# A change to a kernel

A Trainium2 kernel in Tile for eight cores. Each change is traced through the code before it is run; then its result is given, and at the end why.

## The inputs

From the reference program:

~~~python
kernel_name = 'mk_adj_resnorm_d4_adj_r2_ae16e1'
~~~

The reference program's inputs, by name, type and shape, before any split over the cores:

~~~text
x: bfloat16 [16, 512, 128]
adj: bfloat16 [512, 512]
L0_gnn_alpha_train: bfloat16 [512]
L0_gnn_w: bfloat16 [128, 128]
L0_gnn_d: bfloat16 [128]
L0_gnn_fc_in_w: bfloat16 [128, 128]
L0_gnn_fc_in_b: bfloat16 [128]
L1_gnn_W1: bfloat16 [256, 128]
L1_gnn_b1: bfloat16 [256]
L1_gnn_g1: bfloat16 [256]
L1_gnn_be1: bfloat16 [256]
L1_gnn_W2: bfloat16 [128, 256]
L1_gnn_b2: bfloat16 [128]
L1_gnn_g2: bfloat16 [128]
L1_gnn_be2: bfloat16 [128]
L2_gnn_W: bfloat16 [128, 384]
L3_gnn_W: bfloat16 [128, 128]
L3_gnn_a: bfloat16 [256, 1]
~~~

## The kernel

This version passes the check below.

~~~python
from math import comb
import concourse.bass as bass
from concourse import mybir
F32 = mybir.dt.float32
BF = mybir.dt.bfloat16
AF = mybir.ActivationFunctionType
ALU = mybir.AluOpType
AX = mybir.AxisListType
ET = mybir.EngineType
GROUPS = [list(range(8))]
DT = 0.125
EPS = 1e-5
def input_shard_spec():
    return {"x": (("core_a", "core_b", "hbm"), None, None)}
def kernel(tc, ins, outs):
    nc = tc.nc
    out = outs[0]
    x, adj = ins["x"], ins["adj"]
    V, S, P, T, D = nc.vector, nc.scalar, nc.gpsimd, nc.tensor, nc.sync
    with (
        tc.tile_pool(name="sb", bufs=1) as sb,
        tc.tile_pool(name="wk", bufs=2) as wk,
        tc.tile_pool(name="ps", bufs=1, space=bass.MemoryType.PSUM) as ps,
    ):
        ms = tc.manual_schedule(engines={ET.PE, ET.Activation, ET.DVE})
        ms.__enter__()
        def bank(tag, shape, dt=F32):
            return ps.tile(shape, dt, name="p" + tag, tag=tag)
        def blk(tile_, t, u):
            return tile_[:, t].rearrange("p (q u) -> p q u", u=4)[:, :, u]
        idf = sb.tile([128, 128], F32, name="idf")
        P.memset(idf[:], 0.0)
        P.affine_select(out=idf[:], in_=idf[:], compare_op=ALU.not_equal, fill=1.0, base=0,
                        pattern=[[-1, 128]], channel_multiplier=1)
        vv = sb.tile([128, 4, 128], BF, name="vv")
        bpad = sb.tile([128, 3, 128], BF, name="bpad")
        ctab = sb.tile([128, 8, 9], F32, name="ctab")
        va = sb.tile([128, 2, 4, 4, 33], BF, name="va")
        wh = sb.tile([128, 2, 4, 129], BF, name="wh")
        P.memset(ctab[:], 0.0)
        for k in range(8):
            for p in range(8 - k):
                P.memset(ctab[:, k, p:p + 1], DT * comb(k + p, k) + (1.0 if k == 0 and p == 0 else 0.0))
            P.memset(ctab[:, k, 8:9], float(comb(8, k)))
        P.memset(vv[:], 0.0)
        P.memset(vv[:, :, 0:1], 1.0)
        P.memset(bpad[:], 0.0)
        P.memset(va[:, :, :, :, 32:33], 1.0)
        P.memset(wh[:, :, :, 128:129], 1.0)
        A_sb = sb.tile([128, 4, 512], BF, name="A_sb")
        x_sb = sb.tile([128, 2, 4, 128], BF, name="x_sb")
        w_sb = sb.tile([128, 128], BF, name="w_sb")
        fc_sb = sb.tile([128, 128], BF, name="fc_sb")
        al_sb = sb.tile([128, 4], BF, name="al_sb")
        d_sb = sb.tile([128, 1], F32, name="d_sb")
        d_bf = sb.tile([128, 1], BF, name="d_bf")
        fb_sb = sb.tile([128, 1], BF, name="fb_sb")
        W1_sb = sb.tile([128, 2, 128], BF, name="W1_sb")
        W2_sb = sb.tile([128, 256], BF, name="W2_sb")
        gb_bf = sb.tile([128, 6], BF, name="gb_bf")
        qkv_sb = sb.tile([128, 384], BF, name="qkv_sb")
        W3_sb = sb.tile([128, 128], BF, name="W3_sb")
        a3_sb = sb.tile([128, 2], BF, name="a3_sb")
        adjv = adj.rearrange("(p t) j -> p t j", t=4)
        D.dma_start(out=w_sb[:], in_=ins["L0_gnn_w"][:, :])
        S.dma_start(out=al_sb[:], in_=ins["L0_gnn_alpha_train"].rearrange("(p t) -> p t", t=4))
        S.dma_start(out=d_bf[:], in_=ins["L0_gnn_d"].rearrange("(p o) -> p o", o=1))
        D.dma_start(out=A_sb[:, 0:2], in_=adjv[:, 0:2])
        S.dma_start(out=A_sb[:, 2:4], in_=adjv[:, 2:4])
        D.dma_start(out=fc_sb[:], in_=ins["L0_gnn_fc_in_w"][:, :])
        D.dma_start(out=x_sb[:], in_=x.rearrange("b (p t) d -> p b t d", t=4))
        D.dma_start(out=fb_sb[:], in_=ins["L0_gnn_fc_in_b"].rearrange("(p o) -> p o", o=1))
        D.dma_start(out=W1_sb[:], in_=ins["L1_gnn_W1"].rearrange("(f p) d -> p f d", p=128))
        D.dma_start(out=W2_sb[:], in_=ins["L1_gnn_W2"][:, :])
        D.dma_start(out=W3_sb[:], in_=ins["L3_gnn_W"][:, :])
        D.dma_start(out=qkv_sb[:], in_=ins["L2_gnn_W"][:, :])
        D.dma_start(out=gb_bf[:, 0:2], in_=ins["L1_gnn_g1"].rearrange("(f p) -> p f", p=128))
        D.dma_start(out=gb_bf[:, 2:4], in_=ins["L1_gnn_be1"].rearrange("(f p) -> p f", p=128))
        D.dma_start(out=gb_bf[:, 4:5], in_=ins["L1_gnn_g2"].rearrange("(p o) -> p o", o=1))
        D.dma_start(out=gb_bf[:, 5:6], in_=ins["L1_gnn_be2"].rearrange("(p o) -> p o", o=1))
        D.dma_start(out=a3_sb[:], in_=ins["L3_gnn_a"].rearrange("(c p) o -> p (c o)", p=128))
        S.preload_act_table_set("natural_log_exp_and_others")
        def gather(dst, src, pattern="R p f -> S p R f"):
            with tc.collective(replica_groups=GROUPS, shared_outs=[dst], sems=1) as cc:
                inc = cc.remote_dma_broadcast_einops(dst, src, remote_sem=cc.sems[0], repeat=pattern)
                cc.wait_inc(cc.sems[0], inc, acquire=[dst])
        def mm(o, lhsT, rhs, start, stop):
            T.matmul(o, lhsT=lhsT, rhs=rhs, start=start, stop=stop, skip_group_check=True)
        def warm(dst, n, cols=512):
            for _ in range(n):
                T.matmul(dst[:, 0:cols], lhsT=zw[:, 0:128], rhs=zw[:, 0:cols], start=True, stop=True)
        def gather(dst, src, pattern="R p f -> S p R f"):
            with tc.collective(replica_groups=GROUPS, shared_outs=[dst], sems=1) as cc:
                inc = cc.remote_dma_broadcast_einops(dst, src, remote_sem=cc.sems[0], repeat=pattern)
                cc.wait_inc(cc.sems[0], inc, acquire=[dst])
        def mm(o, lhsT, rhs, start, stop):
            T.matmul(o, lhsT=lhsT, rhs=rhs, start=start, stop=stop, skip_group_check=True)
        def warm(dst, n, cols=512):
            for _ in range(n):
                T.matmul(dst[:, 0:cols], lhsT=zw[:, 0:128], rhs=zw[:, 0:cols], start=True, stop=True)
        pid = nc.vector.partition_id()
        zw = sb.tile([128, 512], BF, name="zw")
        V.memset(zw[:], 0.0)
        pwc = bank("A2", [128, 2, 512])
        warm(pwc[:, 0], 6)
        ones = sb.tile([128, 128], BF, name="ones")
        V.memset(ones[:], 1.0)
        eps = sb.tile([128, 1], F32, name="eps")
        V.memset(eps[:], EPS)
        idb = sb.tile([128, 128], BF, name="idb")
        V.tensor_copy(out=idb[:], in_=idf[:])
        F = sb.tile([128, 7, 128], F32, name="F")
        Rb = sb.tile([128, 9, 128], BF, name="Rb")
        cen = Rb[:, 8]
        V.tensor_scalar(out=F[:, 0], in0=idf[:], scalar1=-1.0 / 128, scalar2=None, op0=ALU.add)
        V.tensor_copy(out=cen, in_=F[:, 0])
        i875 = sb.tile([128, 128], F32, name="i875")
        V.tensor_scalar(out=i875[:], in0=idf[:], scalar1=1.0 - DT, scalar2=None, op0=ALU.mult)
        s_c = sb.tile([128, 4], F32, name="s_c")
        ns_c = sb.tile([128, 4], F32, name="ns_c")
        S.activation(out=s_c[:], in_=al_sb[:], func=AF.Exp, scale=-1.0)
        V.tensor_scalar(out=s_c[:], in0=s_c[:], scalar1=1.0, scalar2=2.0 / DT, op0=ALU.add, op1=ALU.mult)
        V.reciprocal(out=s_c[:], in_=s_c[:])
        V.tensor_scalar(out=ns_c[:], in0=s_c[:], scalar1=-1.0, scalar2=None, op0=ALU.mult)
        V.tensor_scalar(out=d_sb[:], in0=d_bf[:], scalar1=0.0, scalar2=1.0, op0=ALU.max, op1=ALU.min)
        wT = sb.tile([128, 128], F32, name="wT")
        wdT = sb.tile([128, 128], F32, name="wdT")
        pw = bank("s0", [128, 128], BF)
        T.transpose(pw[:], w_sb[:], idb[:])
        warm(pwc[:, 0], 2)
        V.tensor_copy(out=wT[:], in_=pw[:])
        V.tensor_scalar(out=wdT[:], in0=pw[:], scalar1=d_sb[:], scalar2=DT, op0=ALU.mult, op1=ALU.mult)
        W1f = sb.tile([128, 128], F32, name="W1f")
        mm(pwc[:, 1, 0:128], wT[:], wdT[:], True, False)
        mm(pwc[:, 1, 0:128], idf[:], i875[:], False, True)
        M_sb = sb.tile([128, 4, 512], BF, name="M_sb")
        MT = sb.tile([128, 4, 512], BF, name="MT")
        AT = sb.tile([128, 4, 512], BF, name="AT")
        pat = bank("A1", [128, 4, 4, 128], BF)
        pm0 = bank("A0", [128, 2, 4, 256], BF)
        pmt = [bank("s0", [128, 4, 128], BF)[:], bank("s1", [128, 4, 128], BF)[:], pm0[:, 0, :, 0:128], pm0[:, 1, :, 0:128]]
        def mscale(t, eng):
            if eng == "v":
                V.tensor_scalar(out=M_sb[:, t], in0=A_sb[:, t], scalar1=s_c[:, t:t + 1], scalar2=None, op0=ALU.mult)
            else:
                S.activation(out=M_sb[:, t], in_=A_sb[:, t], func=AF.Copy, scale=s_c[:, t:t + 1])
        def mdiag(t):
            dg = blk(M_sb, t, t)
            V.scalar_tensor_tensor(out=dg, in0=idb[:], scalar=ns_c[:, t:t + 1], in1=dg, op0=ALU.mult, op1=ALU.add)
        def atr(t):
            for mt in range(4):
                T.transpose(pat[:, t, mt], blk(A_sb, t, mt), idb[:])
        def mtr(t):
            for mt in range(4):
                T.transpose(pmt[t][:, mt], blk(M_sb, t, mt), idb[:])
        def mtev(t, eng):
            eng(out=MT[:, :, t * 128:(t + 1) * 128], in_=pmt[t])
        mscale(3, "s")
        S.copy(out=W1f[:], in_=pwc[:, 1, 0:128])
        for t in range(3):
            mscale(t, "v")
            mdiag(t)
        mdiag(3)
        atr(0)
        mtr(0)
        atr(1)
        mm(pwc[:, 0, 0:128], W1f[:], F[:, 0], True, False)
        mm(pwc[:, 0, 128:256], W1f[:], W1f[:], False, True)
        mtr(1)
        atr(2)
        mtr(2)
        atr(3)
        mtr(3)
        mtev(0, S.copy)
        mtev(1, S.copy)
        S.copy(out=F[:, 1:3], in_=pwc[:, 0, 0:256].rearrange("p (a b) -> p a b", a=2))
        mtev(2, V.tensor_copy)
        mtev(3, V.tensor_copy)
        mtb = sb.tile([128, 4, 64], BF, name="mtb")
        V.tensor_copy(out=mtb[:], in_=MT[:, :, bass.ds(pid * 64, 64)])
        mm(pwc[:, 1, 0:384], F[:, 2], F[:, 0:3], True, True)
        S.copy(out=F[:, 3:6], in_=pwc[:, 1, 0:384].rearrange("p (a b) -> p a b", a=3))
        ck = sb.tile([128, 9], F32, name="ck")
        V.tensor_copy(out=ck[:], in_=ctab[:, bass.ds(pid, 1), :].rearrange("p a c -> p (a c)"))
        cidk = sb.tile([128, 8, 128], BF, name="cidk")
        for p in range(8):
            V.tensor_scalar(out=cidk[:, p], in0=idb[:], scalar1=ck[:, p:p + 1], scalar2=None, op0=ALU.mult)
        c2 = sb.tile([128, 4, 64], BF, name="c2")
        c3 = sb.tile([128, 4, 64], BF, name="c3")
        c2all = sb.tile([128, 8, 256], BF, name="c2all")
        c3all = sb.tile([128, 4, 8, 64], BF, name="c3all")
        xT = sb.tile([128, 2, 4, 128], BF, name="xT")
        def mpow(src, dst, tag):
            pc = bank(tag, [128, 4, 64])
            for mt in range(4):
                for kt in range(4):
                    mm(pc[:, mt], blk(M_sb, kt, mt), src[:, kt], kt == 0, kt == 3)
            V.tensor_copy(out=dst[:], in_=pc[:])
        mpow(mtb, c2, "s0")
        gather(c2all[:], c2[:].rearrange("p a b -> p (a b)"))
        px = bank("s1", [128, 2, 4, 128], BF)
        for b in range(2):
            for t in range(4):
                T.transpose(px[:, b, t], x_sb[:, b, t], idb[:])
        V.tensor_copy(out=xT[:], in_=px[:])
        mm(pwc[:, 0, 0:256], F[:, 5], F[:, 0:2], True, False)
        mm(pwc[:, 0, 256:512], F[:, 5], F[:, 3:5], False, True)
        S.copy(out=F[:, 6], in_=pwc[:, 0, 0:128])
        for p, sl in ((1, 1), (2, 3), (3, 4)):
            V.tensor_copy(out=Rb[:, 8 - p], in_=F[:, sl])
        mpow(c2, c3, "s1")
        gather(c3all[:], c3[:], "R p m c -> S p m R c")
        M2T = c2all[:].rearrange("p r (m c) -> p r m c", m=4)
        M3T = c3all[:].rearrange("p m r c -> p m (r c)")
        mm(pwc[:, 1, 0:128], F[:, 5], F[:, 6], True, True)
        for q in range(4):
            (S.copy if q % 2 else V.tensor_copy)(out=Rb[:, 4 - q], in_=pwc[:, 0, q * 128:(q + 1) * 128])
        V.tensor_copy(out=Rb[:, 0], in_=pwc[:, 1, 0:128])
        fck = sb.tile([128, 128], BF, name="fck")
        fbk = sb.tile([128, 1], BF, name="fbk")
        rsel = sb.tile([128, 128], BF, name="rsel")
        V.tensor_scalar(out=fck[:], in0=fc_sb[:], scalar1=ck[:, 8:9], scalar2=None, op0=ALU.mult)
        V.tensor_scalar(out=fbk[:], in0=fb_sb[:], scalar1=ck[:, 8:9], scalar2=None, op0=ALU.mult)
        V.tensor_copy(out=rsel[:], in_=Rb[:, bass.ds(pid, 1), :].rearrange("p a c -> p (a c)"))
        MxT = sb.tile([128, 2, 4, 128], BF, name="MxT")
        M2xT = sb.tile([128, 2, 4, 128], BF, name="M2xT")
        def mx(b):
            pm = bank("s%d" % b, [128, 512])
            for mt in range(4):
                mm(pm[:], x_sb[:, b, mt], MT[:, mt], mt == 0, mt == 3)
            S.copy(out=MxT[:, b].rearrange("p a b -> p (a b)"), in_=pm[:])
        mx(0)
        pg = bank("A0", [128, 2, 512])
        for p in range(8):
            mm(pg[:, 0, 0:128], cidk[:, p], Rb[:, 8 - p], p == 0, False)
        mm(pg[:, 0, 0:128], fck[:], rsel[:], False, False)
        mm(pg[:, 0, 128:129], rsel[:], fbk[:], False, True)
        mm(pg[:, 1, 0:128], fc_sb[:], cen, True, False)
        mm(pg[:, 1, 128:129], cen, fb_sb[:], False, True)
        gk = sb.tile([128, 130], BF, name="gk")
        g8 = sb.tile([128, 130], BF, name="g8")
        gall = sb.tile([128, 8, 130], BF, name="gall")
        V.tensor_copy(out=gk[:, 0:129], in_=pg[:, 0, 0:129])
        V.memset(gk[:, 129:130], 0.0)
        gather(gall[:], gk[:])
        V.tensor_copy(out=g8[:, 0:129], in_=pg[:, 1, 0:129])
        mx(1)
        for t in range(4):
            S.copy(out=AT[:, :, t * 128:(t + 1) * 128], in_=pat[:, t])
        rsum = sb.tile([128, 4], F32, name="rsum")
        dgs = sb.tile([128, 4], F32, name="dgs")
        junk = sb.tile([128, 4, 128], F32, name="junk")
        for t in range(4):
            V.tensor_reduce(out=rsum[:, t:t + 1], in_=A_sb[:, t], axis=AX.X, op=ALU.add)
            P.tensor_tensor(out=junk[:, t], in0=blk(A_sb, t, t), in1=idf[:], op=ALU.mult)
        V.scalar_tensor_tensor(out=vv[:, :, 1], in0=rsum[:], scalar=-1.0, in1=s_c[:], op0=ALU.add, op1=ALU.mult)
        for b in range(2):
            pm = bank("s%d" % b, [128, 512])
            for mt in range(4):
                mm(pm[:], x_sb[:, b, mt], M2T[:, :, mt], mt == 0, mt == 3)
            if b:
                V.tensor_copy(out=M2xT[:, b].rearrange("p a b -> p (a b)"), in_=pm[:])
            else:
                S.copy(out=M2xT[:, b].rearrange("p a b -> p (a b)"), in_=pm[:])
        pv_ = bank("A0", [128, 2, 512])
        for t in range(4):
            for mt in range(4):
                mm(pv_[:, 0, t:t + 1], MT[:, mt, t * 128:(t + 1) * 128], vv[:, mt, 1:2], mt == 0, mt == 3)
        for mt in range(4):
            for kt in range(4):
                mm(pv_[:, 1, mt:mt + 1], blk(A_sb, kt, mt), ones[:, 0:1], kt == 0, kt == 3)
        V.tensor_copy(out=vv[:, :, 2], in_=pv_[:, 0, 0:4])
        V.tensor_reduce(out=dgs[:], in_=junk[:], axis=AX.X, op=ALU.add)
        V.tensor_tensor(out=dgs[:], in0=rsum[:], in1=dgs[:], op=ALU.subtract)
        dinv = sb.tile([128, 4], F32, name="dinv")
        V.tensor_tensor(out=dinv[:], in0=pv_[:, 1, 0:4], in1=dgs[:], op=ALU.add)
        S.activation(out=dinv[:], in_=dinv[:], func=AF.Ln, bias=1.0)
        S.activation(out=dinv[:], in_=dinv[:], func=AF.Exp, scale=-0.5)
        vT = sb.tile([128, 4, 128], BF, name="vT")
        beta = sb.tile([128, 3, 128], BF, name="beta")
        for i in range(2):
            V.tensor_copy(out=bpad[:, i, 0:3], in_=gall[:, 3 * i:3 * i + 3, 128])
        V.tensor_copy(out=bpad[:, 2, 0:2], in_=gall[:, 6:8, 128])
        V.tensor_copy(out=bpad[:, 2, 2:3], in_=g8[:, 128:129])
        pvt = bank("s0", [128, 7, 128], BF)
        for t in range(4):
            T.transpose(pvt[:, t], vv[:, t], idb[:])
        pqs = {}
        def qpart(i, r, lt, first=False, last=False):
            k = 3 * i + r
            g = g8[:, 0:128] if k == 8 else gall[:, k, 0:128]
            for t in range(4):
                for b in range(2):
                    mm(pqs[i][:, t, b], lt[:, b, t], g, first and b == 0 and t % 2 == 0,
                       last and b == 1 and t % 2 == 1)
        def qbias(i):
            for t in range(4):
                mm(pqs[i][:, t], vT[:, t], beta[:, i].unsqueeze(1).to_broadcast([128, 2, 128]), False, False)
        def m3y(i, Y):
            for t in range(4):
                for mt in range(4):
                    mm(pqs[i][:, t], M3T[:, mt, t * 128:(t + 1) * 128], Y[:, mt], False, mt == 3 and t % 2 == 1)
        def yev(i):
            Y = wk.tile([128, 4, 2, 128], BF, name="Y", tag="Y")
            V.tensor_copy(out=Y[:, 0:2], in_=pqs[i][:, 0:2])
            S.copy(out=Y[:, 2:4], in_=pqs[i][:, 2:4])
            return Y
        pqs[2] = bank("A2", [128, 4, 2, 128])
        qpart(2, 2, M2xT, first=True)
        for i in range(3):
            T.transpose(pvt[:, 4 + i], bpad[:, i], idb[:])
        V.tensor_copy(out=vT[:], in_=pvt[:, 0:4])
        S.copy(out=beta[:], in_=pvt[:, 4:7])
        qpart(2, 0, xT)
        qpart(2, 1, MxT)
        for t in range(4):
            mm(pqs[2][:, t], vT[:, t], beta[:, 2].unsqueeze(1).to_broadcast([128, 2, 128]), False, t % 2 == 1)
        Y = yev(2)
        pqs[1] = bank("A1", [128, 4, 2, 128])
        qpart(1, 0, xT, first=True)
        qpart(1, 1, MxT)
        qbias(1)
        qpart(1, 2, M2xT)
        mkT = sb.tile([128, 4, 512], BF, name="mkT")
        dgd = sb.tile([128, 4, 128], BF, name="dgd")
        for t in range(4):
            V.tensor_scalar(out=dgd[:, t], in0=idb[:], scalar1=dinv[:, t:t + 1], scalar2=None, op0=ALU.mult)
        pdb = bank("s1", [128, 512])
        mm(pdb[:], ones[:], dgd[:], True, True)
        dbc = sb.tile([128, 512], BF, name="dbc")
        S.copy(out=dbc[:], in_=pdb[:])
        m3y(1, Y)
        AhT = sb.tile([128, 4, 512], BF, name="AhT")
        def ahat(mt):
            V.tensor_scalar(out=mkT[:, mt], in0=AT[:, mt], scalar1=0.0, scalar2=None, op0=ALU.not_equal)
            dg = AT[:, mt, mt * 128:(mt + 1) * 128]
            V.tensor_tensor(out=dg, in0=dg, in1=idb[:], op=ALU.add)
            V.scalar_tensor_tensor(out=AhT[:, mt], in0=AT[:, mt], scalar=dinv[:, mt:mt + 1], in1=dbc[:], op0=ALU.mult, op1=ALU.mult)
        ahat(0)
        Y = yev(1)
        pqs[0] = bank("A0", [128, 4, 2, 128])
        qpart(0, 1, MxT, first=True)
        qpart(0, 2, M2xT)
        qpart(0, 0, xT)
        qbias(0)
        for mt in range(1, 4):
            ahat(mt)
        m3y(0, Y)
        z0 = pqs[0]
        nmk = sb.tile([128, 4, 512], BF, name="nmk")
        for mt in range(4):
            P.tensor_scalar(out=nmk[:, mt], in0=mkT[:, mt], scalar1=-1.0, scalar2=1e30, op0=ALU.add, op1=ALU.mult)
        W1T = sb.tile([128, 2, 128], BF, name="W1T")
        W2T = sb.tile([128, 2, 128], BF, name="W2T")
        W3T = sb.tile([128, 128], BF, name="W3T")
        pt = bank("s0", [128, 5, 128], BF)
        for f in range(2):
            T.transpose(pt[:, f], W1_sb[:, f], idb[:])
            T.transpose(pt[:, 2 + f], W2_sb[:, f * 128:(f + 1) * 128], idb[:])
        T.transpose(pt[:, 4], W3_sb[:], idb[:])
        pdum = bank("A1", [128, 512])
        warm(pdum, 12)
        def stats_v(z, rs):
            n = len(z)
            st = wk.tile([128, n, 6], F32, name="lst", tag="lst%d" % n)
            mv = wk.tile([128, n, 2], F32, name="lmv", tag="lmv%d" % n)
            for t in range(n):
                V.bn_stats(out=st[:, t], in_=z[t])
            for t in range(n):
                V.bn_aggr(out=mv[:, t], in_=st[:, t])
            return mv
        def rstd(rs, var, scale=1.0):
            S.activation(out=rs, in_=var, func=AF.Ln, bias=eps[:], scale=scale)
            S.activation(out=rs, in_=rs, func=AF.Exp, scale=-0.5)
        def stats_s(z):
            n = len(z)
            sq = wk.tile([128, n], F32, name="lsq", tag="lsq%d" % n)
            jk = wk.tile([128, n, 128], BF, name="ljk", tag="ljk%d" % n)
            for t in range(n):
                S.activation(out=jk[:, t], in_=z[t], func=AF.Square, accum_out=sq[:, t:t + 1])
            return sq
        x1 = sb.tile([128, 2, 4, 128], BF, name="x1")
        rsA = wk.tile([128, 4], F32, name="rsA", tag="rsA")
        rsB = wk.tile([128, 4], F32, name="rsB", tag="rsB")
        mvA = stats_v([z0[:, t, b] for t in (0, 1) for b in (0, 1)], rsA)
        sqB = stats_s([z0[:, t, b] for t in (2, 3) for b in (0, 1)])
        rstd(rsA[:], mvA[:, :, 1])
        rstd(rsB[:], sqB[:], 1.0 / 128)
        for rs_, t0 in ((rsA, 0), (rsB, 2)):
            V.tensor_tensor(out=x1[:, :, t0:t0 + 2].rearrange("p b t d -> p t b d"), in0=z0[:, t0:t0 + 2],
                            in1=rs_[:].rearrange("p (t b) -> p t b", b=2).unsqueeze(3).to_broadcast([128, 2, 2, 128]), op=ALU.mult)
        S.copy(out=W1T[:], in_=pt[:, 0:2])
        S.copy(out=W2T[:], in_=pt[:, 2:4])
        S.copy(out=W3T[:], in_=pt[:, 4])
        gb = sb.tile([128, 6], F32, name="gb")
        aggT = sb.tile([128, 2, 512], BF, name="aggT")
        hps = [bank("A%d" % (f + 1), [128, 2, 512]) for f in range(2)]
        st1 = sb.tile([128, 2, 2, 6], F32, name="st1")
        def agg(b):
            pm = bank("s%d" % b, [128, 512])
            for mt in range(4):
                mm(pm[:], x1[:, b, mt], AhT[:, mt], mt == 0, mt == 3)
            S.copy(out=aggT[:, b], in_=pm[:])
        def hid(b):
            for f in range(2):
                mm(hps[f][:, b], W1T[:, f], aggT[:, b], True, True)
                V.bn_stats(out=st1[:, f, b], in_=hps[f][:, b])
        agg(0)
        agg(1)
        hid(0)
        hid(1)
        st1a = sb.tile([128, 8, 24], F32, name="st1a")
        gather(st1a[:], st1[:].rearrange("p a b c -> p (a b c)"))
        W3e = sb.tile([128, 129], BF, name="W3e")
        wa1 = sb.tile([128, 128], BF, name="wa1")
        pwa = bank("s1", [128, 132])
        mm(pwa[:, 0:128], W3T[:], cen, True, False)
        mm(pwa[:, 128:130], W3T[:], a3_sb[:], False, True)
        V.tensor_copy(out=W3e[:, 0:128], in_=pwa[:, 0:128])
        V.tensor_copy(out=W3e[:, 128:129], in_=pwa[:, 129:130])
        V.tensor_copy(out=wa1[:], in_=pwa[:, 128:129].to_broadcast([128, 128]))
        V.tensor_copy(out=gb[:], in_=gb_bf[:])
        pdum = bank("s0", [128, 512])
        warm(pdum, 10)
        mv1 = sb.tile([128, 2, 2], F32, name="mv1")
        st1c = sb.tile([128, 2, 8, 12], F32, name="st1c")
        V.tensor_copy(out=st1c[:].rearrange("p f r c -> p r f c"), in_=st1a[:].rearrange("p r (f c) -> p r f c", f=2))
        for f in range(2):
            V.bn_aggr(out=mv1[:, f], in_=st1c[:, f].rearrange("p r c -> p (r c)"))
        rs1 = sb.tile([128, 2], F32, name="rs1")
        sc1 = sb.tile([128, 2], F32, name="sc1")
        nsh1 = sb.tile([128, 2], F32, name="nsh1")
        sh1 = sb.tile([128, 1], F32, name="sh1")
        rstd(rs1[:], mv1[:, :, 1])
        V.tensor_tensor(out=sc1[:], in0=rs1[:], in1=gb[:, 0:2], op=ALU.mult)
        V.tensor_tensor(out=nsh1[:], in0=sc1[:], in1=mv1[:, :, 0], op=ALU.mult)
        V.tensor_tensor(out=sh1[:], in0=gb[:, 2:3], in1=nsh1[:, 0:1], op=ALU.subtract)
        V.tensor_tensor(out=nsh1[:, 1:2], in0=nsh1[:, 1:2], in1=gb[:, 3:4], op=ALU.subtract)
        h_sb = sb.tile([128, 2, 2, 512], BF, name="h_sb")
        po = bank("A0", [128, 2, 512])
        st2 = sb.tile([128, 2, 6], F32, name="st2")
        oT = sb.tile([128, 2, 512], BF, name="oT")
        for b in range(2):
            S.activation(out=h_sb[:, 0, b], in_=hps[0][:, b], func=AF.Relu, scale=sc1[:, 0:1], bias=sh1[:])
            V.tensor_scalar(out=h_sb[:, 1, b], in0=hps[1][:, b], scalar1=sc1[:, 1:2], scalar2=nsh1[:, 1:2], op0=ALU.mult, op1=ALU.max)
        warm(pdum, 4)
        for b in range(2):
            for f in range(2):
                mm(po[:, b], W2T[:, f], h_sb[:, f, b], f == 0, f == 1)
        for b in range(2):
            V.bn_stats(out=st2[:, b], in_=po[:, b])
            S.copy(out=oT[:, b], in_=po[:, b])
        st2a = sb.tile([128, 8, 12], F32, name="st2a")
        gather(st2a[:], st2[:].rearrange("p a b -> p (a b)"))
        pz = bank("A2", [128, 2, 2, 2, 128])
        for h in range(2):
            for b in range(2):
                mm(pz[:, h, b], idb[:], x1[:, b, 2 * h:2 * h + 2], b == 0, False)
        warm(pdum, 8)
        mv2 = sb.tile([128, 2], F32, name="mv2")
        V.bn_aggr(out=mv2[:], in_=st2a[:].rearrange("p r c -> p (r c)"))
        rs2 = sb.tile([128, 1], F32, name="rs2")
        sc2 = sb.tile([128, 1], F32, name="sc2")
        sh2 = sb.tile([128, 1], F32, name="sh2")
        rstd(rs2[:], mv2[:, 1:2])
        csc = sb.tile([128, 128], BF, name="csc")
        csh = sb.tile([128, 128], BF, name="csh")
        V.tensor_tensor(out=sc2[:], in0=rs2[:], in1=gb[:, 4:5], op=ALU.mult)
        V.tensor_scalar(out=csc[:], in0=cen, scalar1=sc2[:], scalar2=None, op0=ALU.mult)
        V.tensor_tensor(out=sh2[:], in0=sc2[:], in1=mv2[:, 0:1], op=ALU.mult)
        V.tensor_tensor(out=sh2[:], in0=gb[:, 5:6], in1=sh2[:], op=ALU.subtract)
        V.tensor_scalar(out=csh[:], in0=cen, scalar1=sh2[:], scalar2=None, op0=ALU.mult)
        x2 = sb.tile([128, 2, 4, 128], BF, name="x2")
        for b in range(2):
            for h in range(2):
                for t in range(2):
                    mm(pz[:, h, b, t], oT[:, b, (2 * h + t) * 128:(2 * h + t + 1) * 128], csc[:], False, False)
        for h in range(2):
            mm(pz[:, h], ones[:], csh[:].unsqueeze(1).unsqueeze(1).to_broadcast([128, 2, 2, 128]), False, True)
        x2T = sb.tile([128, 2, 4, 128], BF, name="x2T")
        qT = sb.tile([128, 2, 512], BF, name="qT")
        kT = sb.tile([128, 2, 512], BF, name="kT")
        z2 = sb.tile([128, 2, 4, 128], F32, name="z2")
        x3 = sb.tile([128, 2, 4, 128], BF, name="x3")
        x3T = sb.tile([128, 2, 4, 128], BF, name="x3T")
        z3 = sb.tile([128, 2, 4, 128], F32, name="z3")
        x4 = sb.tile([128, 2, 4, 128], BF, name="x4")
        outv = out.rearrange("(r b) (p t) d -> b p r t d", b=2, t=4)
        rs_l = sb.tile([128, 2, 2, 2], F32, name="rs_l")
        pdum = bank("s1", [128, 512])
        warm(pdum, 12)
        for b in range(2):
            mvA = stats_v([pz[:, 0, b, t] for t in range(2)], None)
            sqB = stats_s([pz[:, 1, b, t] for t in range(2)])
            S.activation(out=rs_l[:, 1, b], in_=sqB[:], func=AF.Ln, bias=eps[:], scale=1.0 / 128)
            S.activation(out=rs_l[:, 0, b], in_=mvA[:, :, 1], func=AF.Ln, bias=eps[:])
            S.activation(out=rs_l[:, :, b], in_=rs_l[:, :, b], func=AF.Exp, scale=-0.5)
        def x2_apply(b):
            V.tensor_tensor(out=x2[:, b].rearrange("p (h t) d -> p h t d", h=2), in0=pz[:, :, b],
                            in1=rs_l[:, :, b].unsqueeze(3).to_broadcast([128, 2, 2, 128]), op=ALU.mult)
        def x2_tr(b, tag):
            pt = bank(tag, [128, 4, 128], BF)
            for t in range(4):
                T.transpose(pt[:, t], x2[:, b, t], idb[:])
            V.tensor_copy(out=x2T[:, b], in_=pt[:])
        def proj_kq(b, dst, off, tag, eng):
            pm = bank(tag, [128, 512])
            mm(pm[:], qkv_sb[:, off:off + 128], x2T[:, b], True, True)
            (S.copy if eng == "s" else V.tensor_copy)(out=dst[:, b], in_=pm[:])
        def proj_v(b, tag):
            pm = bank(tag, [128, 4, 128])
            for t in range(4):
                mm(pm[:, t], x2T[:, b, t], qkv_sb[:, 256:384], t == 0, t == 3)
            V.tensor_copy(out=va[:, b, :, :, 0:32], in_=pm[:].rearrange("p t (h e) -> p t h e", h=4))
        chunks = [(b, ih, hp, jp) for b in range(2) for ih in range(2) for hp in range(2) for jp in range(2)]
        pscs, pvs, pexs, PTs = {}, {}, {}, {}
        def scores(n):
            b, ih, hp, jp = chunks[n]
            psc = pscs[n] = bank("A%d" % (n % 2), [128, 2, 2, 256])
            mm(psc[:, 0], idb[:], nmk[:, 2 * jp:2 * jp + 2, ih * 256:(ih + 1) * 256], True, False)
            mm(psc[:, 1, 0], idb[:], nmk[:, 2 * jp, ih * 256:(ih + 1) * 256], True, False)
            for j in range(2):
                for h in range(2):
                    r0 = 64 * hp + 32 * h
                    jt = 2 * jp + j
                    mm(psc[:, h, j], kT[r0:r0 + 32, b, jt * 128:(jt + 1) * 128], qT[r0:r0 + 32, b, ih * 256:(ih + 1) * 256], False, j == 1)
        def exps(n):
            pexs[n] = wk.tile([128, 2, 2, 256], BF, name="pex", tag="pex", bufs=4)
            S.activation(out=pexs[n][:], in_=pscs[n][:], func=AF.Exp, scale=float(1.0 / 32 ** 0.5))
        def masks(n):
            b, ih, hp, jp = chunks[n]
            PTs[n] = pexs[n]
            V.tensor_tensor(out=pexs[n][:, 1, 1], in0=pexs[n][:, 1, 1], in1=mkT[:, 2 * jp + 1, ih * 256:(ih + 1) * 256], op=ALU.mult)
        def pv_mm(n):
            b, ih, hp, jp = chunks[n]
            if hp == 0 and jp == 0:
                pvs[(b, ih)] = bank("s0", [128, 2, 4, 33])
            pv = pvs[(b, ih)]
            for j in range(2):
                for t in range(2):
                    for h in range(2):
                        mm(pv[:, t, 2 * hp + h], PTs[n][:, h, j, t * 128:(t + 1) * 128], va[:, b, 2 * jp + j, 2 * hp + h],
                           hp == 0 and jp == 0 and j == 0 and t == 0 and h == 0, hp == 1 and jp == 1 and j == 1 and t == 1 and h == 1)
        mv2s = {}
        def z2_fin(b, ih):
            pv = pvs[(b, ih)]
            rec = wk.tile([128, 2, 4, 1], F32, name="rec", tag="rec")
            V.reciprocal(out=rec[:], in_=pv[:, :, :, 32:33])
            zs = z2[:, b, 2 * ih:2 * ih + 2]
            V.tensor_tensor(out=zs.rearrange("p t (h e) -> p t h e", h=4), in0=pv[:, :, :, 0:32], in1=rec[:].to_broadcast([128, 2, 4, 32]), op=ALU.mult)
            V.tensor_tensor(out=zs, in0=zs, in1=x2[:, b, 2 * ih:2 * ih + 2], op=ALU.add)
        def z2_stats(b, ih):
            mv2s[(b, ih)] = stats_v([z2[:, b, 2 * ih + t] for t in range(2)], None)
        rs2s = {}
        def z2_rstd(b, ih):
            rs2s[(b, ih)] = wk.tile([128, 2], F32, name="rs2_", tag="rs2_")
            rstd(rs2s[(b, ih)][:], mv2s[(b, ih)][:, :, 1])
        def x3_apply(b, ih):
            mv, rs_ = mv2s[(b, ih)], rs2s[(b, ih)]
            for t in range(2):
                V.tensor_scalar(out=x3[:, b, 2 * ih + t], in0=z2[:, b, 2 * ih + t], scalar1=mv[:, t, 0:1], scalar2=rs_[:, t:t + 1],
                                op0=ALU.subtract, op1=ALU.mult)
        r1 = [sb.tile([128, 512], BF, name="r1_%d" % b) for b in range(2)]
        e2 = sb.tile([128, 2, 4], F32, name="e2")
        f2 = sb.tile([128, 2, 4], F32, name="f2")
        pus, ps1s, pws = {}, {}, {}
        def x3_tr(b, ih, tag):
            pt = bank(tag, [128, 2, 128], BF)
            for t in range(2):
                T.transpose(pt[:, t], x3[:, b, 2 * ih + t], idb[:])
            V.tensor_copy(out=x3T[:, b, 2 * ih:2 * ih + 2], in_=pt[:])
        def l3_s1(b, ih, tag):
            ps1s[(b, ih)] = bank(tag, [128, 256])
            mm(ps1s[(b, ih)][:], wa1[:], x3T[:, b, 2 * ih:2 * ih + 2], True, True)
        def l3_r1(b, ih):
            S.activation(out=r1[b][:, ih * 256:(ih + 1) * 256], in_=ps1s[(b, ih)][:], func=AF.Exp, scale=0.8)
        def l3_wh(b, ih, tag):
            pws[(b, ih)] = bank(tag, [128, 2, 129])
            for t in range(2):
                mm(pws[(b, ih)][:, t], x3T[:, b, 2 * ih + t], W3e[:], t == 0, t == 1)
        def l3_ef(b, ih):
            S.activation(out=e2[:, b, 2 * ih:2 * ih + 2], in_=pws[(b, ih)][:, :, 128], func=AF.Exp)
            S.activation(out=f2[:, b, 2 * ih:2 * ih + 2], in_=pws[(b, ih)][:, :, 128], func=AF.Exp, scale=0.2)
        def l3_whev(b, ih, eng):
            (S.copy if eng == "s" else V.tensor_copy)(out=wh[:, b, 2 * ih:2 * ih + 2, 0:128], in_=pws[(b, ih)][:, :, 0:128])
        started = set()
        gms = {}
        def l3_gmv(b, jt, c0, c1):
            gt = wk.tile([128, 512], BF, name="gt", tag="gt")
            gm = gms[(b, jt, c0)] = sb.tile([128, 512], BF, name="gm%d%d%d" % (b, jt, c0))
            V.tensor_scalar(out=gt[:, c0:c1], in0=r1[b][:, c0:c1], scalar1=e2[:, b, jt:jt + 1], scalar2=f2[:, b, jt:jt + 1], op0=ALU.mult, op1=ALU.max)
            V.tensor_tensor(out=gm[:, c0:c1], in0=gt[:, c0:c1], in1=mkT[:, jt, c0:c1], op=ALU.mult)
        def l3_gmp(b, jt, c0, c1, last=False):
            gm = gms[(b, jt, c0)]
            if b not in pus:
                pus[b] = bank("A2", [128, 4, 256])
            for t in range(c0 // 128, c1 // 128):
                first = (b, t // 2) not in started
                started.add((b, t // 2))
                mm(pus[b][:, t, 0:129], gm[:, t * 128:(t + 1) * 128], wh[:, b, jt], first, (last or (b == 1 and jt == 3 and t < 2)) and t % 2 == 1)
        def l3_gm(b, jt, c0, c1, last=False):
            l3_gmv(b, jt, c0, c1)
            l3_gmp(b, jt, c0, c1, last)
        sq3 = {}
        rs3 = {}
        def l3_z(b, ih):
            pu = pus[b]
            rec = wk.tile([128, 2, 1], F32, name="rec3", tag="rec3")
            V.reciprocal(out=rec[:], in_=pu[:, 2 * ih:2 * ih + 2, 128:129])
            for t in range(2):
                V.scalar_tensor_tensor(out=z3[:, b, 2 * ih + t], in0=pu[:, 2 * ih + t, 0:128], scalar=rec[:, t], in1=x3[:, b, 2 * ih + t], op0=ALU.mult, op1=ALU.add)
        def l3_rstd(b, ih):
            rs3[(b, ih)] = wk.tile([128, 2], F32, name="rs3_", tag="rs3_")
            sq = stats_s([z3[:, b, 2 * ih + t] for t in range(2)])
            rstd(rs3[(b, ih)][:], sq[:], 1.0 / 128)
        def l3_out(b, ih):
            s_ = slice(2 * ih, 2 * ih + 2)
            V.tensor_tensor(out=x4[:, b, s_], in0=z3[:, b, s_], in1=rs3[(b, ih)][:].unsqueeze(2).to_broadcast([128, 2, 128]), op=ALU.mult)
            allx = sb.tile([128, 8, 256], BF, name="allx%d%d" % (b, ih))
            gather(allx[:], x4[:, b, s_].rearrange("p a b -> p (a b)"))
            av = allx[:].rearrange("p r (t d) -> p r t d", t=2)
            D.dma_start(out=outv[b, :, 0:4, s_], in_=av[:, 0:4])
            D.dma_start(out=outv[b, :, 4:8, s_], in_=av[:, 4:8])
        ms.__exit__(None, None, None)
        x2_apply(0)
        x2_tr(0, "s1")
        proj_kq(0, kT, 128, "s0", "s")
        proj_kq(0, qT, 0, "s1", "v")
        proj_v(0, "s1")
        def row_norm(b, ih):
            with tc.high_priority():
                z2_fin(b, ih)
                z2_stats(b, ih)
                z2_rstd(b, ih)
                x3_apply(b, ih)
        def hi(f, *a):
            def g():
                with tc.high_priority():
                    f(*a)
            return g
        def l3_pre(b, ih):
            x3_tr(b, ih, "s1")
            l3_s1(b, ih, "s1")
            l3_r1(b, ih)
            l3_wh(b, ih, "s1")
            l3_ef(b, ih)
            l3_whev(b, ih, "s" if b else "v")
        def l3_rest(b):
            for jt in range(4):
                l3_gm(b, jt, 0, 512, jt == 3)
            for ih in range(2):
                l3_z(b, ih)
                l3_rstd(b, ih)
                l3_out(b, ih)
        def chunk(n):
            scores(n)
            exps(n)
            masks(n)
            pv_mm(n)
        for n in range(4):
            chunk(n)
            if n == 1:
                x2_apply(1)
                x2_tr(1, "s1")
                proj_kq(1, kT, 128, "s1", "v")
                proj_kq(1, qT, 0, "s1", "v")
                proj_v(1, "s1")
        row_norm(0, 0)
        for n in range(4, 8):
            chunk(n)
        with tc.high_priority():
            l3_pre(0, 0)
            row_norm(0, 1)
            l3_pre(0, 1)
            l3_rest(0)
        for n in range(8, 12):
            chunk(n)
        row_norm(1, 0)
        for n in range(12, 16):
            chunk(n)
        l3_pre(1, 0)
        row_norm(1, 1)
        l3_pre(1, 1)
        l3_rest(1)
~~~

## The check

Each version is built for the chip and then run in the instruction-level simulator with its race detector on. The run must end, and the outputs must be finite and agree with the reference within bounds. A version can fail by a data race, a semaphore race, a deadlock, NaN or inf, wrong values, a read of memory that it has not written, or a refusal by the build. The simulator fills memory that was never written with NaN and refuses most reads of bytes that still belong to an earlier tile. Tile gives a tile its slot at its first write; tiles of one tag take their slots in the order in which the code first writes them, while other ready work may be reordered; a deadlock over slots is found when the kernel is built.

## Change 1, to the kernel above

~~~diff
--- before.py
+++ after.py
@@ -353,11 +353,13 @@
         W1T = sb.tile([128, 2, 128], BF, name="W1T")
         W2T = sb.tile([128, 2, 128], BF, name="W2T")
         W3T = sb.tile([128, 128], BF, name="W3T")
-        pt = bank("s0", [128, 5, 128], BF)
+        pt = bank("s0", [128, 7, 128], BF)
         for f in range(2):
             T.transpose(pt[:, f], W1_sb[:, f], idb[:])
             T.transpose(pt[:, 2 + f], W2_sb[:, f * 128:(f + 1) * 128], idb[:])
         T.transpose(pt[:, 4], W3_sb[:], idb[:])
+        for i in range(2):
+            T.transpose(pt[:, 5 + i], qkv_sb[:, i * 128:(i + 1) * 128], idb[:])
         pdum = bank("A1", [128, 512])
         warm(pdum, 12)
         def stats_v(z, rs):
@@ -392,6 +394,9 @@
         S.copy(out=W1T[:], in_=pt[:, 0:2])
         S.copy(out=W2T[:], in_=pt[:, 2:4])
         S.copy(out=W3T[:], in_=pt[:, 4])
+        qkT = sb.tile([128, 2, 128], BF, name="qkT")
+        S.copy(out=qkT[:], in_=pt[:, 5:7])
+        mh = sb.tile([128, 4, 128], BF, name="mh")
         gb = sb.tile([128, 6], F32, name="gb")
         aggT = sb.tile([128, 2, 512], BF, name="aggT")
         hps = [bank("A%d" % (f + 1), [128, 2, 512]) for f in range(2)]
@@ -420,7 +425,11 @@
         V.tensor_copy(out=W3e[:, 128:129], in_=pwa[:, 129:130])
         V.tensor_copy(out=wa1[:], in_=pwa[:, 128:129].to_broadcast([128, 128]))
         V.tensor_copy(out=gb[:], in_=gb_bf[:])
-        pdum = bank("s0", [128, 512])
+        pmh = bank("s0", [128, 4, 128])
+        for h in range(4):
+            mm(pmh[:, h], qkT[32 * h:32 * h + 32, 0], qkT[32 * h:32 * h + 32, 1], h == 0, h == 3)
+        S.copy(out=mh[:], in_=pmh[:])
+        pdum = bank("s1", [128, 512])
         warm(pdum, 10)
         mv1 = sb.tile([128, 2, 2], F32, name="mv1")
         st1c = sb.tile([128, 2, 8, 12], F32, name="st1c")
@@ -478,8 +487,7 @@
         for h in range(2):
             mm(pz[:, h], ones[:], csh[:].unsqueeze(1).unsqueeze(1).to_broadcast([128, 2, 2, 128]), False, True)
         x2T = sb.tile([128, 2, 4, 128], BF, name="x2T")
-        qT = sb.tile([128, 2, 512], BF, name="qT")
-        kT = sb.tile([128, 2, 512], BF, name="kT")
+        yT = sb.tile([128, 2, 4, 512], BF, name="yT")
         z2 = sb.tile([128, 2, 4, 128], F32, name="z2")
         x3 = sb.tile([128, 2, 4, 128], BF, name="x3")
         x3T = sb.tile([128, 2, 4, 128], BF, name="x3T")
@@ -503,10 +511,10 @@
             for t in range(4):
                 T.transpose(pt[:, t], x2[:, b, t], idb[:])
             V.tensor_copy(out=x2T[:, b], in_=pt[:])
-        def proj_kq(b, dst, off, tag, eng):
+        def proj_y(b, h, tag, eng):
             pm = bank(tag, [128, 512])
-            mm(pm[:], qkv_sb[:, off:off + 128], x2T[:, b], True, True)
-            (S.copy if eng == "s" else V.tensor_copy)(out=dst[:, b], in_=pm[:])
+            mm(pm[:], mh[:, h], x2T[:, b], True, True)
+            (S.copy if eng == "s" else V.tensor_copy)(out=yT[:, b, h], in_=pm[:])
         def proj_v(b, tag):
             pm = bank(tag, [128, 4, 128])
             for t in range(4):
@@ -518,19 +526,16 @@
             b, ih, hp, jp = chunks[n]
             psc = pscs[n] = bank("A%d" % (n % 2), [128, 2, 2, 256])
             mm(psc[:, 0], idb[:], nmk[:, 2 * jp:2 * jp + 2, ih * 256:(ih + 1) * 256], True, False)
-            mm(psc[:, 1, 0], idb[:], nmk[:, 2 * jp, ih * 256:(ih + 1) * 256], True, False)
             for j in range(2):
                 for h in range(2):
-                    r0 = 64 * hp + 32 * h
-                    jt = 2 * jp + j
-                    mm(psc[:, h, j], kT[r0:r0 + 32, b, jt * 128:(jt + 1) * 128], qT[r0:r0 + 32, b, ih * 256:(ih + 1) * 256], False, j == 1)
+                    mm(psc[:, h, j], x2T[:, b, 2 * jp + j], yT[:, b, 2 * hp + h, ih * 256:(ih + 1) * 256], h == 1 and j == 0, j == 1)
         def exps(n):
             pexs[n] = wk.tile([128, 2, 2, 256], BF, name="pex", tag="pex", bufs=4)
             S.activation(out=pexs[n][:], in_=pscs[n][:], func=AF.Exp, scale=float(1.0 / 32 ** 0.5))
         def masks(n):
             b, ih, hp, jp = chunks[n]
             PTs[n] = pexs[n]
-            V.tensor_tensor(out=pexs[n][:, 1, 1], in0=pexs[n][:, 1, 1], in1=mkT[:, 2 * jp + 1, ih * 256:(ih + 1) * 256], op=ALU.mult)
+            V.tensor_tensor(out=pexs[n][:, 1], in0=pexs[n][:, 1], in1=mkT[:, 2 * jp:2 * jp + 2, ih * 256:(ih + 1) * 256], op=ALU.mult)
         def pv_mm(n):
             b, ih, hp, jp = chunks[n]
             if hp == 0 and jp == 0:
@@ -624,8 +629,8 @@
         ms.__exit__(None, None, None)
         x2_apply(0)
         x2_tr(0, "s1")
-        proj_kq(0, kT, 128, "s0", "s")
-        proj_kq(0, qT, 0, "s1", "v")
+        proj_y(0, 0, "s0", "s")
+        proj_y(0, 1, "s1", "v")
         proj_v(0, "s1")
         def row_norm(b, ih):
             with tc.high_priority():
@@ -662,9 +667,12 @@
             if n == 1:
                 x2_apply(1)
                 x2_tr(1, "s1")
-                proj_kq(1, kT, 128, "s1", "v")
-                proj_kq(1, qT, 0, "s1", "v")
+                for h in range(4):
+                    proj_y(1, h, "s1", "v")
                 proj_v(1, "s1")
+            if n == 0:
+                proj_y(0, 2, "s1", "s")
+                proj_y(0, 3, "s1", "v")
         row_norm(0, 0)
         for n in range(4, 8):
             chunk(n)
~~~

### Trace

1. Hunks in order.
 - `pt` on tag s0 grows from 5 to 7 blocks, and two transposes of `qkv_sb` are added.
 - `qkT` (SBUF, 512 B per partition) is copied from `pt[:, 5:7]`, and `mh` (1024 B) is declared.
 - `pmh` on s0 gets four matmuls over partition slices of `qkT`, `S.copy` writes `mh`, and `pdum` moves from s0 to s1.
 - `yT` [128,2,4,512] replaces `qT` and `kT`.
 - `proj_y` replaces `proj_kq`.
 - `scores` loses the mask matmul for `psc[:, 1, 0]` and contracts over 128 rows of `x2T` and `yT`.
 - `masks` covers `pexs[n][:, 1]` for both j.
 - The call sites become `proj_y` for heads 0 and 1, then heads 2 and 3 after chunk 0, and four heads for batch 1 after chunk 1.

2. `pt` space. 7 × 128 × 2 B = 1792 B, inside one 2048 B bank. `qkv_sb[:, i * 128:(i + 1) * 128]` for i = 0, 1 covers columns 0..255, the Q and K weights, which are loaded by `D.dma_start(out=qkv_sb[:], ...)`. The transposes write bf16 with unit step and even runs, so each element lands in place. `S.copy(out=qkT[:], in_=pt[:, 5:7])` reads exactly the blocks written.

3. Algebra. `qkT[e, 0, a]` is Wq[a, e] and `qkT[e, 1, c]` is Wk[c, e]. Since a matmul gives `lhsT.T @ rhs`, `pmh[a, h, c]` is the sum over the 32 e of head h of Wq[a, e]·Wk[c, e]. In `proj_y`, `mh[:, h]` as lhsT gives y[c, i] = Σ_a mh[a, c]·x2T[a, i]. In `scores`, lhsT `x2T[:, b, 2 * jp + j]` gives [j, i] = Σ_c x_j[c]·y[c, i] = k_j·q_i. That is the former product with the same orientation. Rounding moves from q and k to `mh` and y, of similar relative size.

4. `scores` start flags. `psc` is two banks, h picking one. Bank 0: `mm(psc[:, 0], idb[:], nmk...)` starts, then j = 0 and j = 1 add onto it. Bank 1: at j = 0, h = 1 the flag `h == 1 and j == 0` is true, so the whole bank's bits clear and columns 0..255 are written. At j = 1, h = 1 start is False on clear bits, so columns 256..511 are overwritten. No stale sum enters. For n = 0, 7 and 15 the pattern is identical, and `exps` reads all 1024 columns, all written.

5. Masking. Head h = 1 now has no additive mask. `pexs[n][:, 1]` is [128, 2, 256] and `mkT[:, 2 * jp:2 * jp + 2, ih * 256:(ih + 1) * 256]` is [128, 2, 256]. Multiplying exp by 0 or 1 does what adding about -1e30 did, and the former [1, 1] quarter already went through exp without the additive mask. The denominator comes from the ones column in `va`, after the mask.

6. `yT` readers. Chunks 0 and 1 have hp = 0 and read heads 0 and 1, written before the loop. Chunk 2 has hp = 1 and reads heads 2 and 3, written by `proj_y(0, 2, ...)` and `proj_y(0, 3, ...)` after chunk 0. Batch 1 starts at chunk 8, with all heads written after chunk 1. Every read has its writer earlier in the code.

7. Slots. On s0: `pt`, then `pm` of `agg(0)`, then `pmh`, then `proj_y(0, 0)`. `pmh` waits for the `aggT` copy, which stands earlier in ScalarE's order. On s1: `pwa`, then `pdum` through `warm(pdum, 8)`, then the next `pdum`. No s1 tile is first written between `pdum`'s uses. `S.copy(out=mh[:])` waits only for PE work already issued. No cycle shows. SBUF grows by 4096 + 512 + 1024 = 5632 B, with no sign of nearness to the limit.

8. `pmh` on the array: `mm(pmh[:, h], qkT[32 * h:32 * h + 32, 0], qkT[32 * h:32 * h + 32, 1], h == 0, h == 3)`. For h = 0, 1, 2, 3 the operands start at partitions 0, 32, 64 and 96 with K = 32, all legal. So the four matmuls sit in row groups 0 to 3. Each output covers partitions 0..127. `pmh` is [128, 4, 128] fp32, 4 × 512 B = 2048 B, exactly one bank: h = 0 writes bytes 0..511, h = 3 writes 1536..2047. All four write the same bank and all four quadrants.

9. Is anything ordering them? All are on the PE, adjacent, with no wait between. The Trainium skill's tensor engine page says matmuls in distinct row groups run concurrently, about 4 ns apart, while one with 128 columns lasts far longer. They therefore overlap. Its PSUM page says different row tiles may not access one bank at the same time, that software must keep them apart, and that such writes raise a collision at four or more fp32 columns per matmul; here there are 128. Tile leaves two PE instructions to queue order, which does not suffice across row tiles.

10. Does the earlier code contain the same pattern? The removed `scores` used row tiles r0 = 64·hp + 32·h, but h also chose the bank: rows 0..31 went to `psc[:, 0]` and rows 32..63 to `psc[:, 1]`. The full-height `idb` matmuls occupied every row group. So within a chunk that code kept the 32-row tiles in separate banks, and `pmh` is the only place where four of them share one.

11. Numerically, the start flag at h = 0 clears the bank, and later heads overwrite clear bits only if the order holds; with overlap that is not assured either. The first fault met is the unordered row-tile writes to `pmh`'s bank, present on every schedule because PE order is fixed there. All else closes. The forecast is a PSUM bank conflict at `pmh`; the remaining doubt is whether the detector models row tiles.

Verdict before the run: it fails with a data race (chance of passing: 17 in 100).

### Result

The version failed with a data race.

~~~text
concourse.bass_interp.WorkerRaceCondition: Worker process crashed during simulation: 1 (exit code 1), 2 (exit code 1), 3 (exit code 1), 4 (exit code 1), 5 (exit code 1), 6 (exit code 1), 7 (exit code 1), 8 (exit code 1)
Worker 1 raised bass_rust.PsumBankConflict: PSUM bank conflict (core 0): PE WRITE(ps0_754) and the earlier PE WRITE(ps0_754) both use PSUM bank 2, partitions 0-31, and nothing orders them: the earlier instruction is PE instruction #606 and engine PE is only synchronized with PE instructions through #596. PSUM collision: two Tensor Engine matmuls from different row tiles (stationary operands at SBUF partitions 0 and 32, tiling mode 32x128) write the same PSUM bank quadrant (partitions 0-127 and 0-127) without ordering. The PE array runs different row tiles of one tiling mode concurrently; on tr [cut]
Prior Instruction I-755 :  PE Matmult out=[dt.float32@ps0_754_set:[[512, 128], [1, 128]]] in=[dt.bfloat16@qkT_712_set+128:[[256, 32], [1, 128]], dt.bfloat16@qkT_712_set:[[256, 32], [1, 128]]] start_tensor_calc=True stop_tensor_calc=False tile_size=(32, 128) tile_position=(0, 0) ldweights=False  layer=timed_kernel
Current Instruction I-756 :  PE Matmult out=[dt.float32@ps0_754_set+128:[[512, 128], [1, 128]]] in=[dt.bfloat16@qkT_712_set+8320:[[256, 32], [1, 128]], dt.bfloat16@qkT_712_set+8192:[[256, 32], [1, 128]]] start_tensor_calc=False stop_tensor_calc=False tile_size=(32, 128) tile_position=(32, 0) ldweights=False  layer=timed_kernel
Prior Instruction Traceback:
File "kernel.py", line 430, in kernel
mm(pmh[:, h], qkT[32 * h:32 * h + 32, 0], qkT[32 * h:32 * h + 32, 1], h == 0, h == 3)
File "kernel.py", line 97, in mm
T.matmul(o, lhsT=lhsT, rhs=rhs, start=start, stop=stop, skip_group_check=True)
~~~

## Trying a fix

Steps 8 and 9 found it: I-755 and I-756 are the h = 0 and h = 1 matmuls into `pmh`, row positions 0 and 32, sharing PSUM bank 2. PE #606 is unordered, synchronization reaching only #596. Zero-padded Q blocks give every head one full-height row tile.

~~~diff
--- before.py
+++ after.py
@@ -395,6 +395,9 @@
         S.copy(out=W2T[:], in_=pt[:, 2:4])
         S.copy(out=W3T[:], in_=pt[:, 4])
-        qkT = sb.tile([128, 2, 128], BF, name="qkT")
-        S.copy(out=qkT[:], in_=pt[:, 5:7])
+        qkT = sb.tile([128, 5, 128], BF, name="qkT")
+        V.memset(qkT[:], 0.0)
+        for h in range(4):
+            S.copy(out=qkT[32 * h:32 * h + 32, h], in_=pt[32 * h:32 * h + 32, 5])
+        S.copy(out=qkT[:, 4], in_=pt[:, 6])
         mh = sb.tile([128, 4, 128], BF, name="mh")
         gb = sb.tile([128, 6], F32, name="gb")
@@ -428,5 +431,5 @@
         pmh = bank("s0", [128, 4, 128])
         for h in range(4):
-            mm(pmh[:, h], qkT[32 * h:32 * h + 32, 0], qkT[32 * h:32 * h + 32, 1], h == 0, h == 3)
+            mm(pmh[:, h], qkT[:, h], qkT[:, 4], h == 0, h == 3)
         S.copy(out=mh[:], in_=pmh[:])
         pdum = bank("s1", [128, 512])
~~~

All four matmuls now contract 128 rows, so queue order suffices. Zeros remove the other heads' products; the start flag and disjoint columns remain correct. `qkT` grows from 512 to 1280 bytes per partition, with ample room by the printed tile sizes. The memset precedes the slice copies, and no PSUM tile is added. The new `scores` has no row tiles either. The remaining risk is rounding of the combined weights or an unseen slot cycle. Chance of passing: 88 in 100.

The patched version passed the check.

The run confirms that the patched version builds, runs without a reported race and agrees with the reference; it was not run on a chip. The patch cures the fault: the row tiles are gone, with no wait added between the matmuls. It gives up the overlap of the four K = 32 matmuls, and adds a memset, four more copies (five in place of one) and 768 B of SBUF per partition. The printed matmuls show no other place to mend.

## Why change 1 failed

The deciding rule is in the message and on the Trainium skill's PSUM page: different row tiles of one tiling mode may not write one bank quadrant unordered, and PE queue order does not supply that order. Before the change, within a chunk h chose both the row tile and the bank of `psc`, which kept the chunk's two 32-row tiles apart. The fault holds on a chip too: the PSUM page reports error 1004 for such writes at four or more fp32 columns, and each has 128 here (not run).

The trace in hindsight. The trace's forecast was right, and by the true cause; steps 8 and 9 decided it. Recounted: `pt` is 1792 B and `pmh` 2048 B.

Step 7 holds: "SBUF grows by 4096 + 512 + 1024 = 5632 B" is the net growth. `yT` is 2 × 4 × 512 × 2 = 8192 B, and the removed `qT` and `kT` free 2 × 2048 = 4096 B. With the larger `qkT`, the patched version's growth over the kernel is 6400 B.

The result settles step 11's doubt whether the detector models row tiles: it does. The patched version keeps the rest of the change, so its run supports steps 2 to 6 in the simulator, though no run tested one of those hunks alone.

To carry over. When matmuls contract over partition blocks shorter than 128, such as 32 rows, check that no two of one tiling mode with different starting partitions write the same PSUM bank and quadrant, unless a wait or an explicit drain orders them; queue order on the PE does not separate such row tiles.
